# A change to a kernel

A Trainium2 kernel in Tile for eight cores. Each change is traced through the code before it is run; then its result is given, and at the end why.

## The inputs

From the reference program:

~~~python
kernel_name = 'mk_prb_d1_jaxref_r4_78d7f6'
_drawn_inputs = setup_float32
def setup_float32(seed: int=0):
    np.random.seed(seed)
    _w = jnp.asarray
    def _L0_attn_setup():
        import jax, jax.numpy as jnp
        import numpy as np
        D_MODEL = 256
        D_STATE = 16
        D_CONV = 4
        EXPAND = 2
        D_INNER = D_MODEL * EXPAND
        B_SZ = 2
        SEQ = 1024
        key = jax.random.key(0)
        ks = jax.random.split(key, 11)
        rn = lambda i, shape, scale=1.0: jax.random.normal(ks[i], shape, jnp.float32) * scale
        return {'x': rn(0, (B_SZ, SEQ, D_MODEL)), 'W_in': rn(1, (D_MODEL, D_INNER), D_MODEL ** (-0.5)), 'b_in': rn(2, (D_INNER,), 0.01), 'conv_w': rn(3, (D_INNER, 1, D_CONV), 0.1), 'conv_b': rn(4, (D_INNER,), 0.01), 'A': rn(5, (D_STATE, D_STATE), 0.1), 'Bp': rn(6, (D_STATE,)), 'Cp': rn(7, (D_STATE,)), 'Dp': rn(8, (1,)), 'W_out': rn(9, (D_INNER, D_MODEL), D_INNER ** (-0.5)), 'b_out': rn(10, (D_MODEL,), 0.01)}
    _L0_attn_in = _L0_attn_setup()
    def _L0_ffn_setup():
        import jax, jax.numpy as jnp
        import numpy as np
        NUM_HEADS = 16
        TOP_K = 2
        key = jax.random.key(0)
        ks = jax.random.split(key, 5)
        B, S, D, E = (4, 512, 256, 8)
        scale = 0.02
        return {'x': jax.random.normal(ks[0], (B, S, D), dtype=jnp.float32), 'W_qkv': jax.random.normal(ks[1], (D, 3 * D), dtype=jnp.float32) * scale, 'b_qkv': jnp.zeros((3 * D,), dtype=jnp.float32), 'W_gate': jax.random.normal(ks[2], (D, E), dtype=jnp.float32) * scale, 'b_gate': jnp.zeros((E,), dtype=jnp.float32), 'W_experts': jax.random.normal(ks[3], (E, D, D), dtype=jnp.float32) * scale, 'b_experts': jnp.zeros((E, D), dtype=jnp.float32)}
    _L0_ffn_in = _L0_ffn_setup()
    _d = {'L0_attn_x': _L0_attn_in['x'], 'L0_attn_W_in': _L0_attn_in['W_in'], 'L0_attn_b_in': _L0_attn_in['b_in'], 'L0_attn_conv_w': _L0_attn_in['conv_w'], 'L0_attn_conv_b': _L0_attn_in['conv_b'], 'L0_attn_A': _L0_attn_in['A'], 'L0_attn_Bp': _L0_attn_in['Bp'], 'L0_attn_Cp': _L0_attn_in['Cp'], 'L0_attn_Dp': _L0_attn_in['Dp'], 'L0_attn_W_out': _L0_attn_in['W_out'], 'L0_attn_b_out': _L0_attn_in['b_out'], 'L0_ffn_W_qkv': _L0_ffn_in['W_qkv'], 'L0_ffn_b_qkv': _L0_ffn_in['b_qkv'], 'L0_ffn_W_gate': _L0_ffn_in['W_gate'], 'L0_ffn_b_gate': _L0_ffn_in['b_gate'], 'L0_ffn_W_experts': _L0_ffn_in['W_experts'], 'L0_ffn_b_experts': _L0_ffn_in['b_experts']}
    _x0 = _d['L0_attn_x']
    _d['L0_attn_x'] = jax.random.normal(jax.random.fold_in(jax.random.key(0), 1), (8, 512, 256), dtype=_x0.dtype)
    del _x0
    return _d
def setup_float32(seed=0):
    import zlib
    import numpy as np
    out = dict(_drawn_inputs(seed))
    spreads = {'L0_ffn_b_qkv': (0.0, 0.1),
     'L0_ffn_b_gate': (0.0, 0.273),
     'L0_ffn_b_experts': (0.0, 0.361)}
    factors = {'L0_attn_b_in': 8.0, 'L0_attn_b_out': 6.082, 'L0_ffn_W_qkv': 4.433}
    for name, (base, spread) in spreads.items():
        noise = np.random.default_rng([zlib.crc32(name.encode()), seed]).standard_normal(out[name].shape)
        drawn = base * np.exp(spread * noise) if base else spread * noise
        out[name] = jnp.asarray(drawn.astype(out[name].dtype))
    for name, factor in factors.items():
        out[name] = (out[name] * factor).astype(out[name].dtype)
    return out
def setup_inputs():
    return {k: jnp.asarray(v).astype(jnp.bfloat16) for k, v in setup_float32(0).items()}
~~~

## The kernel

This version passes the check below. Lines that stand in the diff are not repeated here, as marked.

~~~python
import concourse.bass as bass
import concourse.tile as tile
from concourse import mybir
from concourse.libnrt import PhysicalAddress, get_dma_mask_from_physical, logical_to_physical_core_id
BF = mybir.dt.bfloat16
F32 = mybir.dt.float32
ALU = mybir.AluOpType
AF = mybir.ActivationFunctionType
AX = mybir.AxisListType
ENG = mybir.EngineType
ALL = ("core_a", "core_b", "hbm")
def input_shard_spec():
    return {"L0_attn_x": (ALL, None, None)}
def kernel(tc: tile.TileContext, ins: dict, outs: list) -> None:
    nc = tc.nc
    with (
        tc.sbuf_pool(name="const", bufs=1) as cp,
        tc.sbuf_pool(name="work", bufs=2) as wp,
        tc.sbuf_pool(name="pt", bufs=14) as ptp,
# ... lines 20 to 26 stand in the diff
    ts = bass.ts
    with tc.collective(replica_groups=[list(range(8))], shared_outs=[e[:] for e in every], sems=4) as cc:
        for arm in tc.SwitchCoreId([ENG.Pool, ENG.SP], n=128):
            rank = arm.logical % 8
            base = arm.logical - rank
            dst = PhysicalAddress.from_phys(logical_to_physical_core_id(base))
            if rank == 0:
                cc.wait_entry_barrier(synchronizes=[e[:] for e in every])
                total = 0
                for r in range(1, 8):
                    m = get_dma_mask_from_physical(logical_to_physical_core_id(base + r), dst.phys)
                    total += bin(m).count("1")
                for s in range(4):
                    nc.sync.dma_start(out=out[0, ts(s, 128), :], in_=o_sb[s][:])
                    cc.wait_inc(cc.sems[s], total, acquire=[every[s][:]])
                    nc.sync.dma_start(out=out[1:8, ts(s, 128), :].rearrange("r p d -> p r d"), in_=every[s][:])
            else:
                mask = get_dma_mask_from_physical(int(arm) % 128, dst.phys)
# ... lines 45 to 50 stand in the diff
    kp = nc.dram_tensor("kp_scratch", [1, 640], BF)
    cd = nc.dram_tensor("c_scratch", [32, 128], BF)
    x = ins["L0_attn_x"]
    x_sb = cp.tile([128, 4, 256], BF, name="x_sb")
    xv = x[0, :, :].rearrange("(s p) d -> p s d", p=128)
    nc.sync.dma_start(out=x_sb[:, 0:2, :], in_=xv[:, 0:2, :])
    nc.scalar.dma_start(out=x_sb[:, 2:4, :], in_=xv[:, 2:4, :])
    a_bf = cp.tile([16, 32], BF, name="a_bf")
    A = ins["L0_attn_A"]
    nc.scalar.dma_start(out=a_bf[:, 0:16], in_=A[:, :])
    nc.scalar.dma_start(out=a_bf[:, 16:32], in_=A[:, :].rearrange("i j -> j i"))
    wqkv = cp.tile([128, 2, 768], BF, name="wqkv")
    wv = ins["L0_ffn_W_qkv"][:, :].rearrange("(c p) n -> p c n", p=128)
    nc.sync.dma_start(out=wqkv[:, :, 0:512], in_=wv[:, :, 0:512])
    bq_bf = cp.tile([128, 6], BF, name="bq_bf")
    nc.sync.dma_start(out=bq_bf[:], in_=ins["L0_ffn_b_qkv"][:].rearrange("(c p) -> p c", p=128))
    bc_bf = cp.tile([16, 2], BF, name="bc_bf")
    nc.sync.dma_start(out=bc_bf[:, 0:1], in_=ins["L0_attn_Bp"][:].unsqueeze(1))
    nc.sync.dma_start(out=bc_bf[:, 1:2], in_=ins["L0_attn_Cp"][:].unsqueeze(1))
    nc.sync.dma_start(out=wqkv[:, :, 512:768], in_=wv[:, :, 512:768])
    wones = cp.tile([128, 512], BF, name="wones")
    V.memset(wones[:], 1.0)
    ones = wones[:, 0:128]
    dum = cp.tile([128, 1], F32, name="dum")
    V.memset(dum[:], 0.0)
    zk = cp.tile([1, 128], BF, name="zk")
    V.memset(zk[:], 0.0)
    eps = cp.tile([128, 1], F32, name="eps")
    V.memset(eps[:], 1e-5)
    S.activation(out=dum[:], in_=dum[:], func=AF.Sqrt)
    ident = cp.tile([128, 128], BF, name="ident")
    P.affine_select(out=ident[:], in_=ones, pattern=[[-1, 128]], base=0, channel_multiplier=1,
                    compare_op=ALU.is_equal, fill=0.0)
    wg = cp.tile([128, 2, 8], BF, name="wg")
    P.dma_start(out=wg[:], in_=ins["L0_ffn_W_gate"][:, :].rearrange("(c p) n -> p c n", p=128))
    bg = cp.tile([128, 8], BF, name="bg")
    P.dma_start(out=bg[:], in_=ins["L0_ffn_b_gate"][:].unsqueeze(0).broadcast_to([128, 8]))
    ones_f = cp.tile([128, 4, 2], F32, name="ones_f")
    P.memset(ones_f[:], 1.0)
    blk = cp.tile([128, 4, 2], F32, name="blk")
    P.affine_select(out=blk[:], in_=ones_f[:], pattern=[[-32, 4], [-16, 2]], base=0, channel_multiplier=1,
                    compare_op=ALU.is_ge, fill=0.0)
    P.affine_select(out=blk[:], in_=blk[:], pattern=[[32, 4], [16, 2]], base=15, channel_multiplier=-1,
                    compare_op=ALU.is_ge, fill=0.0)
    vext = cp.tile([128, 4, 16, 17], BF, name="vext")
    P.memset(vext[:, :, :, 16:17], 1.0)
    S0 = cp.tile([16, 32], F32, name="S0")
    X = cp.tile([16, 16], F32, name="Xall")
    Y = cp.tile([16, 32], F32, name="Yall")
    P.tensor_copy(out=X[:, 0:1], in_=bc_bf[:, 0:1])
    P.tensor_copy(out=Y[:, 0:1], in_=bc_bf[:, 1:2])
    nc.sync.dma_start(out=kp[0:1, 0:128], in_=zk[:])
    d_bf = cp.tile([1, 1], BF, name="d_bf")
    nc.sync.dma_start(out=d_bf[:], in_=ins["L0_attn_Dp"][:].unsqueeze(1))
    cw_bf = cp.tile([128, 4, 4], BF, name="cw_bf")
    nc.sync.dma_start(out=cw_bf[:], in_=ins["L0_attn_conv_w"][:, 0, :].rearrange("(c p) j -> p c j", p=128))
    cb_bf = cp.tile([128, 4, 2], BF, name="cb_bf")
    nc.sync.dma_start(out=cb_bf[:, :, 0], in_=ins["L0_attn_conv_b"][:].rearrange("(c p) -> p c", p=128))
    nc.sync.dma_start(out=cb_bf[:, :, 1], in_=ins["L0_attn_b_in"][:].rearrange("(c p) -> p c", p=128))
    win = cp.tile([128, 2, 512], BF, name="win")
    nc.sync.dma_start(out=win[:], in_=ins["L0_attn_W_in"][:, :].rearrange("(c p) n -> p c n", p=128))
    wex = cp.tile([128, 8, 2, 256], BF, name="wex")
    for e2 in range(2):
# ... lines 114 to 144 stand in the diff
    rstd = cp.tile([128, 4], F32, name="rstd")
    xn = cp.tile([128, 4, 256], BF, name="xn")
    xnT = cp.tile([128, 2, 512], BF, name="xnT")
    for h in range(2):
        for s in (2 * h, 2 * h + 1):
            V.bn_stats(out=st6[:, s, :], in_=x_sb[:, s, :])
        for s in (2 * h, 2 * h + 1):
            V.bn_aggr(out=mv[:, s, :], in_=st6[:, s, :])
        S.activation(out=rstd[:, ts(h, 2)], in_=mv[:, ts(h, 2), 1], func=AF.Sqrt, bias=eps[:])
    S.activation(out=dum[:], in_=dum[:], func=AF.Exp)
    S.activation(out=S0[:], in_=a_bf[:], func=AF.Tanh)
    for h in range(2):
        V.reciprocal(out=rstd[:, ts(h, 2)], in_=rstd[:, ts(h, 2)])
        for s in (2 * h, 2 * h + 1):
            V.tensor_scalar(out=xn[:, s, :], in0=x_sb[:, s, :], scalar1=mv[:, s, 0:1], scalar2=rstd[:, s:s + 1],
                            op0=ALU.subtract, op1=ALU.mult)
    for h in range(2):
        tp = scp.tile([128, 2, 2, 128], BF, name="tp", tag="sc")
        for si in range(2):
            for c in range(2):
                T.transpose(out=tp[:, c, si, :], in_=xn[:, h * 2 + si, ts(c, 128)], identity=ident[:])
        dummy(2 - h)
        V.tensor_copy(out=xnT[:, :, ts(h, 256)], in_=tp[:].rearrange("p c s t -> p c (s t)"))
    mk = cp.tile([128, 2], F32, name="mk")
    bq = cp.tile([128, 6], F32, name="bq")
    V.tensor_reduce(out=mk[:], in_=blk[:].rearrange("p g e -> p e g"), axis=AX.X, op=ALU.add)
    V.tensor_copy(out=bq[:], in_=bq_bf[:])
# ... lines 172 to 220 stand in the diff
    gm = cp.tile([128, 4, 8], F32, name="gm")
    gi = cp.tile([128, 4, 8], mybir.dt.uint32, name="gi")
    gf = cp.tile([128, 4, 2], F32, name="gf")
    ge = cp.tile([128, 4, 8], F32, name="ge")
    sel = cp.tile([128, 4, 2, 8], F32, name="sel")
    gs = cp.tile([128, 4], F32, name="gs")
    cmb = cp.tile([128, 8, 4], BF, name="cmb")
    io_i = cp.tile([128, 8], mybir.dt.int32, name="io_i")
# ... lines 229 to 266 stand in the diff
    P.memset(upad[:, :, 0:8], 0.0)
    P.memset(brow[:], 0.0)
    P.memset(cT[:], 0.0)
    P.memset(cT[0:32, :], 1.0)
    jrev = cp.tile([128, 128], BF, name="jrev")
    P.affine_select(out=jrev[:], in_=ones, pattern=[[1, 128]], base=-127, channel_multiplier=1,
                    compare_op=ALU.is_equal, fill=0.0)
    nc.sync.dma_start(out=brow[0:8, :], in_=ins["L0_ffn_b_experts"][:, :])
    nc.sync.dma_start(out=brow[8:9, :], in_=ins["L0_attn_b_out"][:].unsqueeze(0))
    nc.sync.dma_start(out=brow[9:10, :], in_=ins["L0_ffn_b_qkv"][512:768].unsqueeze(0))
    cw = cp.tile([128, 4, 4], F32, name="cw")
# ... lines 278 to 424 stand in the diff
~~~

## The check

Each version is built for the chip and then run in the instruction-level simulator with its race detector on. The run must end, and the outputs must be finite and agree with the reference within bounds. A version can fail by a data race, a semaphore race, a deadlock, NaN or inf, wrong values, a read of memory that it has not written, or a refusal by the build. The simulator fills memory that was never written with NaN and refuses most reads of bytes that still belong to an earlier tile. Tile gives a tile its slot at its first write; tiles of one tag take their slots in the order in which the code first writes them, while other ready work may be reordered; a deadlock over slots is found when the kernel is built.

## Change 1, to the kernel above

~~~diff
--- before.py
+++ after.py
@@ -20,7 +20,7 @@
         tc.psum_pool(name="sc", bufs=5) as scp,
         tc.psum_pool(name="mm", bufs=1) as mmp,
     ):
-        if True:
+        with tc.manual_schedule(engines={ENG.PE, ENG.Activation, ENG.DVE, ENG.Pool, ENG.SP}):
             o_sb, every = _body(tc, nc, ins, cp, wp, ptp, scp, mmp)
             _gather(tc, nc, outs[0], o_sb, every)
 def _gather(tc, nc, out, o_sb, every):
@@ -45,6 +45,50 @@
                 for s in range(4):
                     cc.remote_dma(every[s][:, rank - 1, :], o_sb[s][:], remote_sem=cc.sems[s],
                                   pid=dst.pnc, routing_id=dst.rid, dma_engine_mask=mask)
+POOL_CONV = (0,)
+class _Stage:
+    def __init__(self, name, engs, fn, deps, alloc, free, prio, bonus, lag):
+        self.name, self.engs, self.fn, self.deps = name, engs, fn, deps
+        self.alloc, self.free, self.prio, self.bonus, self.lag = alloc, free, prio, bonus, lag
+    def run(self):
+        self.fn(self.eng, self.bank)
+def _order(stages, clock, banks):
+    clock, banks = dict(clock), dict(banks)
+    lat = 0.12
+    done, order, todo = {}, [], list(stages)
+    holder = {h: b for b, h in banks.items() if isinstance(h, str)}
+    while todo:
+        best = None
+        for t in todo:
+            if any(d not in done for d in t.deps):
+                continue
+            bank, ready = None, 0.0
+            if t.alloc:
+                free = [(at, b) for b, at in banks.items() if not isinstance(at, str)]
+                if not free:
+                    continue
+                ready, bank = min(free)
+            for eng, cost in t.engs.items():
+                at = max([clock[eng], ready] + [done[d][0] + (lat if done[d][1] != eng else 0.06) for d in t.deps])
+                key = (at - t.bonus + (cost if len(t.engs) > 1 else 0.0) * 0.5, t.prio)
+                if at <= clock[eng] + t.bonus:
+                    key = (clock[eng], t.prio)
+                if best is None or key < best[0]:
+                    best = (key, t, eng, cost, at, bank)
+        _, t, eng, cost, at, bank = best
+        t.eng, t.bank = eng, bank
+        end = at + cost
+        clock[eng] = end
+        done[t.name] = (end + t.lag, eng)
+        if t.alloc:
+            holder[t.alloc] = bank
+            banks[bank] = t.alloc
+        if t.free:
+            banks[holder.pop(t.free)] = end + lat
+        t.at = at
+        order.append(t)
+        todo.remove(t)
+    return order
 def _body(tc, nc, ins, cp, wp, ptp, scp, mmp):
     ts = bass.ts
     V, P, S, T = nc.vector, nc.gpsimd, nc.scalar, nc.tensor
@@ -114,31 +158,12 @@
         nc.sync.dma_start(out=wex[:, ts(e2, 4), :, :],
                           in_=ins["L0_ffn_W_experts"][ts(e2, 4), :, :].rearrange("e (c p) n -> p e c n", p=128))
     wout = cp.tile([128, 4, 256], BF, name="wout")
-    def general(shape, dt=F32, tag="gen"):
-        return mmp.tile(shape, dt, name=tag, tag=tag)
-    warm = general([128, 512], tag="acc")
+    def general(shape, dt=F32, bank=0):
+        return mmp.tile(shape, dt, name=f"b{bank}", tag=f"b{bank}")
+    warm = general([128, 512], bank=2)
     def dummy(n):
         for _ in range(n):
             T.matmul(warm[:, 0:256], lhsT=ones, rhs=wones[:, 0:256], start=True, stop=True)
-    st = {"S": S0}
-    def chain(step, tag="acc"):
-        small = general([16, 64], tag=tag)
-        sc_ = st["S"]
-        PW, PT = sc_[:, 0:16], sc_[:, 16:32]
-        if step < 8:
-            T.matmul(small[:, 0:16], lhsT=PT, rhs=PW, start=True, stop=True)
-            T.matmul(small[:, 16:32], lhsT=PW, rhs=PT, start=True, stop=True)
-        n = 2 ** step if step < 4 else 2 ** (step - 4)
-        if step < 4:
-            T.matmul(small[:, 32:32 + n], lhsT=PT, rhs=X[:, 0:n], start=True, stop=True)
-        else:
-            T.matmul(small[:, 32:32 + n], lhsT=PW, rhs=Y[:, 0:n], start=True, stop=True)
-        if step < 8:
-            s2 = cp.tile([16, 32], F32, name=f"S{step + 1}")
-            V.tensor_copy(out=s2[:], in_=small[:, 0:32])
-            st["S"] = s2
-        dst = X if step < 4 else Y
-        V.tensor_copy(out=dst[:, n:2 * n], in_=small[:, 32:32 + n])
     dummy(18)
     st6 = cp.tile([128, 4, 6], F32, name="st6")
     mv = cp.tile([128, 4, 2], F32, name="mv")
@@ -172,49 +197,82 @@
     qT = [cp.tile([128, 512], BF, name=f"qT{m}") for m in range(2)]
     kT = [[cp.tile([128, 512], BF, name=f"kT{m}{e}") for e in range(2)] for m in range(2)]
     qk_ps = {}
-    def qk_mm(m):
-        ps = qk_ps[m] = (general([128, 512], tag="gen"), general([128, 512], tag="moe"))
+    def qk_mm(m, w, bank):
+        ps = qk_ps[m, w] = general([128, 512], bank=bank)
         for h in range(2):
-            for w in (1, 0):
-                for c in range(2):
-                    T.matmul(ps[w][:, ts(h, 256)], lhsT=wqkv[:, c, w * 256 + m * 128:w * 256 + (m + 1) * 128],
-                             rhs=xnT[:, c, ts(h, 256)], start=(c == 0), stop=(c == 1))
+            for c in range(2):
+                T.matmul(ps[:, ts(h, 256)], lhsT=wqkv[:, c, w * 256 + m * 128:w * 256 + (m + 1) * 128],
+                         rhs=xnT[:, c, ts(h, 256)], start=(c == 0), stop=(c == 1))
+    def bias_evac(eng, out, ps, bias):
+        if eng == "ACT":
+            S.activation(out=out, in_=ps, func=AF.Identity, bias=bias)
+        else:
+            V.tensor_scalar(out=out, in0=ps, scalar1=bias, scalar2=None, op0=ALU.add)
+    def q_evac(m, eng):
+        bias_evac(eng, qT[m][:], qk_ps[m, 0][:], bq[:, m:m + 1])
     def k_evac(m, e):
-        V.tensor_scalar(out=kT[m][e][:], in0=qk_ps[m][1][:], scalar1=bq[:, 2 + m:3 + m],
+        V.tensor_scalar(out=kT[m][e][:], in0=qk_ps[m, 1][:], scalar1=bq[:, 2 + m:3 + m],
                         scalar2=mk[:, e:e + 1], op0=ALU.add, op1=ALU.mult)
+    st = {"S": S0}
+    stages = []
+    def add(name, eng, cost, fn, deps=(), alloc=None, free=None, prio=50, bonus=0.0, lag=0.0):
+        stages.append(_Stage(name, eng if isinstance(eng, dict) else {eng: cost}, fn, tuple(deps), alloc, free, prio,
+                             bonus, lag))
     t_att = cp.tile([128, 4, 256], F32, name="t_att")
-    pts = {}
-    def batch(k):
+    pts, units, accs = {}, {}, {}
+    def scores(k):
         s, m, e = k // 4, (k // 2) % 2, k % 2
-        units = [scp.tile([128, 4, 128], F32, name="s_ps", tag="sc") for _ in range(4)]
+        for r in range(4):
+            units[k, r] = scp.tile([128, 4, 128], F32, name="s_ps", tag="sc")
         for kt in range(4):
             for r in range(4):
-                T.matmul(units[r][:, kt, :], lhsT=kT[m][e][32 * r:32 * r + 32, ts(kt, 128)],
+                T.matmul(units[k, r][:, kt, :], lhsT=kT[m][e][32 * r:32 * r + 32, ts(kt, 128)],
                          rhs=qT[m][32 * r:32 * r + 32, ts(s, 128)], start=True, stop=True)
+    def exps(k, r):
+        pt = pts[k, r] = ptp.tile([128, 4, 128], BF, name="pt")
+        S.activation(out=pt[:], in_=units.pop((k, r))[:], func=AF.Exp, scale=0.25)
+    def pv(i, e, bank):
+        m = i % 2
+        if e == 0:
+            accs[i] = general([128, 8, 17], bank=bank)
+        acc = accs[i]
         for r in range(4):
-            pt = ptp.tile([128, 4, 128], BF, name="pt")
-            S.activation(out=pt[:], in_=units[r][:], func=AF.Exp, scale=0.25)
-            pts[4 * k + r] = pt
-    def pv(i):
+            pt = pts.pop((2 * i + e, r))
+            hl = 2 * r + e
+            for kt in range(4):
+                T.matmul(acc[:, hl, :], lhsT=pt[:, kt, :], rhs=vext[:, kt, m * 8 + hl, :],
+                         start=(kt == 0), stop=(kt == 3))
+    def norm(i):
         s, m = i // 2, i % 2
-        acc = general([128, 8, 17], tag="acc")
-        for e in range(2):
-            for r in range(4):
-                pt = pts.pop(8 * i + 4 * e + r)
-                hl = 2 * r + e
-                for kt in range(4):
-                    T.matmul(acc[:, hl, :], lhsT=pt[:, kt, :], rhs=vext[:, kt, m * 8 + hl, :],
-                             start=(kt == 0), stop=(kt == 3))
+        acc = accs.pop(i)
         rc = wp.tile([128, 8], F32, name="rc")
         V.reciprocal(out=rc[:], in_=acc[:, :, 16])
         V.tensor_tensor(out=t_att[:, s, ts(m, 128)].rearrange("p (h d) -> p h d", d=16),
                         in0=acc[:, :, 0:16], in1=rc[:].unsqueeze(2).to_broadcast([128, 8, 16]), op=ALU.mult)
-    tasks = []
-    def task(cost, slot=0):
-        def deco(f):
-            tasks.append((cost, slot, f))
-            return f
-        return deco
+    add("k01", "DVE", 0.72, lambda e, b: k_evac(0, 1), free="k0", prio=5)
+    add("q1mm", "PE", 0.55, lambda e, b: qk_mm(1, 0, b), alloc="q1", prio=10)
+    add("k1mm", "PE", 0.55, lambda e, b: qk_mm(1, 1, b), alloc="k1", prio=10)
+    add("q1", {"ACT": 0.57, "DVE": 0.66}, 0, lambda e, b: q_evac(1, e), ["q1mm"], free="q1", prio=10)
+    add("k10", "DVE", 0.72, lambda e, b: k_evac(1, 0), ["k1mm"], prio=10)
+    add("k11", "DVE", 0.72, lambda e, b: k_evac(1, 1), ["k1mm", "k10"], free="k1", prio=20)
+    for k in range(16):
+        kk = ("", "k01", "k10", "k11")[k % 4]
+        deps = [kk] if kk else []
+        if (k // 2) % 2:
+            deps.append("q1")
+        if k:
+            deps.append(f"E{k - 1}.2")
+        if k == 0:
+            deps.append("start")
+        add(f"S{k}", "PE", 0.48, lambda e, b, k=k: scores(k), deps, prio=0, bonus=0.3)
+        for r in range(4):
+            add(f"E{k}.{r}", "ACT", 0.478, lambda e, b, k=k, r=r: exps(k, r), [f"S{k}"], prio=2, bonus=0.1)
+    for i in range(8):
+        for e_ in range(2):
+            deps = ["V0", "V1", f"E{2 * i + e_}.3"] + ([f"P{i}.0"] if e_ else [])
+            add(f"P{i}.{e_}", "PE", 0.43, lambda e, b, i=i, e_=e_: pv(i, e_, b), deps,
+                alloc=None if e_ else f"acc{i}", prio=40 if i < 7 else 3)
+        add(f"N{i}", "DVE", 0.35, lambda e, b, i=i: norm(i), [f"P{i}.1"], free=f"acc{i}", prio=8)
     cbc = cp.tile([128, 8, 512], BF, name="cbc")
     xc = [[cp.tile([128, 2, 256], BF, name=f"xc{h}{e}") for e in range(8)] for h in range(2)]
     g = cp.tile([128, 4, 8], F32, name="g")
@@ -229,38 +287,45 @@
     io_f = cp.tile([128, 8], F32, name="io_f")
     P.iota(io_i[:], pattern=[[1, 8]], base=0, channel_multiplier=0)
     P.tensor_copy(out=io_f[:], in_=io_i[:])
-    qk_mm(0)
-    S.activation(out=qT[0][:], in_=qk_ps[0][0][:], func=AF.Identity, bias=bq[:, 0:1])
-    k_evac(0, 0)
-    chain(0)
-    batch(0)
-    k_evac(0, 1)
-    lg = general([128, 4, 8])
-    for s in range(4):
-        for c in range(2):
-            T.matmul(lg[:, s, :], lhsT=xnT[:, c, ts(s, 128)], rhs=wg[:, c, :], start=(c == 0), stop=(c == 1))
-    V.tensor_tensor(out=g[:], in0=lg[:], in1=bg[:].unsqueeze(1).to_broadcast([128, 4, 8]), op=ALU.add)
-    chain(1)
-    for s in range(4):
-        V.max(out=gm[:, s, :], in_=g[:, s, :])
-    V.tensor_tensor(out=ge[:], in0=g[:], in1=gm[:, :, 0:1].to_broadcast([128, 4, 8]), op=ALU.subtract)
-    S.activation(out=ge[:], in_=ge[:], func=AF.Exp)
-    qk_mm(1)
-    chain(2)
-    S.activation(out=qT[1][:], in_=qk_ps[1][0][:], func=AF.Identity, bias=bq[:, 1:2])
-    k_evac(1, 0)
-    batch(1)
-    chain(3)
-    for s in range(4):
-        V.max_index(out=gi[:, s, :], in_max=gm[:, s, :], in_values=g[:, s, :])
-    V.tensor_copy(out=gf[:], in_=gi[:, :, 0:2])
-    V.tensor_tensor(out=sel[:], in0=gf[:].unsqueeze(3).to_broadcast([128, 4, 2, 8]),
-                    in1=io_f[:].unsqueeze(1).unsqueeze(1).to_broadcast([128, 4, 2, 8]), op=ALU.is_equal)
-    V.tensor_reduce(out=gs[:], in_=ge[:], axis=AX.X, op=ALU.add)
-    V.reciprocal(out=gs[:], in_=gs[:])
-    V.tensor_tensor(out=ge[:], in0=ge[:], in1=gs[:].unsqueeze(2).to_broadcast([128, 4, 8]), op=ALU.mult)
-    V.tensor_tensor(out=sel[:, :, 0, :], in0=sel[:, :, 0, :], in1=sel[:, :, 1, :], op=ALU.add)
-    V.tensor_tensor(out=cmb[:].rearrange("p e s -> p s e"), in0=ge[:], in1=sel[:, :, 0, :], op=ALU.mult)
+    def gate_mm(b):
+        lg = st["lg"] = general([128, 4, 8], bank=b)
+        for s in range(4):
+            for c in range(2):
+                T.matmul(lg[:, s, :], lhsT=xnT[:, c, ts(s, 128)], rhs=wg[:, c, :], start=(c == 0), stop=(c == 1))
+    def gate_max():
+        V.tensor_tensor(out=g[:], in0=st["lg"][:], in1=bg[:].unsqueeze(1).to_broadcast([128, 4, 8]), op=ALU.add)
+        for s in range(4):
+            V.max(out=gm[:, s, :], in_=g[:, s, :])
+        V.tensor_tensor(out=ge[:], in0=g[:], in1=gm[:, :, 0:1].to_broadcast([128, 4, 8]), op=ALU.subtract)
+    def gate_top2():
+        for s in range(4):
+            V.max_index(out=gi[:, s, :], in_max=gm[:, s, :], in_values=g[:, s, :])
+        V.tensor_copy(out=gf[:], in_=gi[:, :, 0:2])
+        V.tensor_tensor(out=sel[:], in0=gf[:].unsqueeze(3).to_broadcast([128, 4, 2, 8]),
+                        in1=io_f[:].unsqueeze(1).unsqueeze(1).to_broadcast([128, 4, 2, 8]), op=ALU.is_equal)
+        V.tensor_tensor(out=sel[:, :, 0, :], in0=sel[:, :, 0, :], in1=sel[:, :, 1, :], op=ALU.add)
+    def gate_comb():
+        V.tensor_reduce(out=gs[:], in_=ge[:], axis=AX.X, op=ALU.add)
+        V.reciprocal(out=gs[:], in_=gs[:])
+        V.tensor_tensor(out=ge[:], in0=ge[:], in1=gs[:].unsqueeze(2).to_broadcast([128, 4, 8]), op=ALU.mult)
+        V.tensor_tensor(out=cmb[:].rearrange("p e s -> p s e"), in0=ge[:], in1=sel[:, :, 0, :], op=ALU.mult)
+    def c_tr(b):
+        cps = st["cps"] = general([32, 128], BF, bank=b)
+        T.transpose(out=cps[:], in_=cmb[:].rearrange("p e s -> p (e s)"), identity=ident[:])
+    def c_out():
+        csb = cp.tile([32, 128], BF, name="csb")
+        V.tensor_copy(out=csb[:], in_=st["cps"][:])
+        nc.sync.dma_start(out=cd[:, :], in_=csb[:])
+        nc.sync.dma_start(out=cbc[:].rearrange("p e t -> p (e t)"),
+                          in_=cd[:, :].rearrange("r t -> (r t)").unsqueeze(0).broadcast_to([128, 4096]))
+        nc.sync.dma_start(out=cT[0:8, :], in_=cd[:, :].rearrange("(e s) t -> e (s t)", e=8))
+    add("lg", "PE", 0.35, lambda e, b: gate_mm(b), alloc="lg", prio=6)
+    add("gmax", "DVE", 0.75, lambda e, b: gate_max(), ["lg"], free="lg", prio=7)
+    add("gexp", "ACT", 0.12, lambda e, b: S.activation(out=ge[:], in_=ge[:], func=AF.Exp), ["gmax"], prio=1)
+    add("gtop", "DVE", 0.75, lambda e, b: gate_top2(), ["gmax"], prio=15)
+    add("gcmb", "DVE", 0.6, lambda e, b: gate_comb(), ["gtop", "gexp"], prio=15)
+    add("ctr", "PE", 0.15, lambda e, b: c_tr(b), ["gcmb"], alloc="cps", prio=4)
+    add("cout", "DVE", 0.15, lambda e, b: c_out(), ["ctr"], free="cps", prio=4, lag=7.5)
     brow = cp.tile([128, 256], BF, name="brow")
     cT = cp.tile([128, 512], BF, name="cT")
     upad = cp.tile([128, 4, 520], BF, name="upad")
@@ -278,147 +343,164 @@
     cb = cp.tile([128, 4, 2], F32, name="cb")
     V.tensor_copy(out=cb[:], in_=cb_bf[:])
     V.tensor_copy(out=cw[:], in_=cw_bf[:])
-    def c_task():
-        cps = general([32, 128], BF)
-        T.transpose(out=cps[:], in_=cmb[:].rearrange("p e s -> p (e s)"), identity=ident[:])
-        csb = cp.tile([32, 128], BF, name="csb")
-        V.tensor_copy(out=csb[:], in_=cps[:])
-        nc.sync.dma_start(out=cd[:, :], in_=csb[:])
-        nc.sync.dma_start(out=cbc[:].rearrange("p e t -> p (e t)"),
-                          in_=cd[:, :].rearrange("r t -> (r t)").unsqueeze(0).broadcast_to([128, 4096]))
-        nc.sync.dma_start(out=cT[0:8, :], in_=cd[:, :].rearrange("(e s) t -> e (s t)", e=8))
-        nc.sync.dma_start(out=wout[:], in_=ins["L0_attn_W_out"][:, :].rearrange("(c p) n -> p c n", p=128))
-    def v_task(s2):
-        ps = general([128, 2, 256], tag="moe")
+    def v_mm(s2, b):
+        ps = st["v", s2] = general([128, 2, 256], bank=b)
         for si in range(2):
             for c in range(2):
                 T.matmul(ps[:, si, :], lhsT=xnT[:, c, ts(s2 * 2 + si, 128)], rhs=wqkv[:, c, 512:768],
                          start=(c == 0), stop=(c == 1))
-        V.tensor_copy(out=vext[:, 2 * s2:2 * s2 + 2, :, 0:16], in_=ps[:].rearrange("p s (h d) -> p s h d", d=16))
+    def v_evac(s2):
+        V.tensor_copy(out=vext[:, 2 * s2:2 * s2 + 2, :, 0:16],
+                      in_=st["v", s2][:].rearrange("p s (h d) -> p s h d", d=16))
+    for s2 in range(2):
+        add(f"Vmm{s2}", "PE", 0.53, lambda e, b, s2=s2: v_mm(s2, b), alloc=f"V{s2}", prio=30)
+        add(f"V{s2}", "DVE", 0.6, lambda e, b, s2=s2: v_evac(s2), [f"Vmm{s2}"], free=f"V{s2}", prio=30)
+    def chain_mm(step, b):
+        ps = st["ch"] = general([16, 64], bank=b)
+        PW, PT = st["S"][:, 0:16], st["S"][:, 16:32]
+        if step < 8:
+            T.matmul(ps[:, 0:16], lhsT=PT, rhs=PW, start=True, stop=True)
+            T.matmul(ps[:, 16:32], lhsT=PW, rhs=PT, start=True, stop=True)
+        n = 2 ** (step % 4) if step < 8 else 16
+        if step < 4:
+            T.matmul(ps[:, 32:32 + n], lhsT=PT, rhs=X[:, 0:n], start=True, stop=True)
+        else:
+            T.matmul(ps[:, 32:32 + n], lhsT=PW, rhs=Y[:, 0:n], start=True, stop=True)
+    def chain_cp(step):
+        ps = st["ch"]
+        n = 2 ** (step % 4) if step < 8 else 16
+        if step < 8:
+            s2 = st["S"] = cp.tile([16, 32], F32, name=f"S{step + 1}")
+            V.tensor_copy(out=s2[:], in_=ps[:, 0:32])
+        dst = X if step < 4 else Y
+        V.tensor_copy(out=dst[:, n:2 * n], in_=ps[:, 32:32 + n])
+    def k_mm(b):
+        st["kps"] = general([32, 16], bank=b)
+        T.matmul(st["kps"][:], lhsT=Y[:], rhs=X[:], start=True, stop=True)
+    def k_out():
+        kf = cp.tile([32, 16], F32, name="kf")
+        V.tensor_copy(out=kf[:], in_=st["kps"][:])
+        V.tensor_tensor(out=kf[0:1, 0:1], in0=kf[0:1, 0:1], in1=d_bf[:], op=ALU.add)
+        kb = cp.tile([32, 16], BF, name="kb")
+        V.tensor_scalar(out=kb[:], in0=kf[:], scalar1=0.5, scalar2=None, op0=ALU.mult)
+        nc.scalar.dma_start(out=kp[0:1, 128:640].rearrange("a (j i) -> (a j) i", i=16), in_=kb[:])
+        hk = st["hk"] = cp.tile([128, 512], BF, name="hk")
+        src = kp[0:1, 0:512]
+        nc.sync.dma_start(out=hk[:], in_=bass.AP(tensor=src.tensor, offset=1, ap=[[1, 128], [1, 512]]))
+    for i in range(9):
+        add(f"cm{i}", "PE", 0.16, lambda e, b, i=i: chain_mm(i, b), [f"cc{i - 1}"] if i else ["start"], alloc=f"ch{i}",
+            prio=1, lag=0.1)
+        add(f"cc{i}", "DVE", 0.17, lambda e, b, i=i: chain_cp(i), [f"cm{i}"], free=f"ch{i}", prio=1)
+    add("km", "PE", 0.1, lambda e, b: k_mm(b), ["cc8"], alloc="km", prio=1, lag=0.1)
+    add("ko", "DVE", 0.35, lambda e, b: k_out(), ["km"], free="km", prio=1, lag=5.2)
+    G = cp.tile([128, 512], BF, name="G")
+    def g_mm(b):
+        st["g"] = general([128, 512], bank=b)
+        T.matmul(st["g"][:], lhsT=jrev[:], rhs=st["hk"][:], start=True, stop=True)
+    add("gm", "PE", 0.27, lambda e, b: g_mm(b), ["ko"], alloc="gm", prio=35)
+    add("G", "DVE", 0.6, lambda e, b: V.tensor_copy(out=G[:], in_=st["g"][:]), ["gm"], free="gm", prio=12)
     yc = {}
     vc = [cp.tile([128, 512], BF, name=f"vc{c}") for c in range(4)]
     vn = cp.tile([128, 4, 512], BF, name="vn")
-    def u_task(c):
-        ps = general([128, 512])
+    yT = [cp.tile([128, 512], BF, name=f"yT{c}") for c in range(4)]
+    def u_mm(c, b):
+        ps = st["u", c] = general([128, 512], bank=b)
         for k in range(2):
             T.matmul(ps[:], lhsT=win[:, k, ts(c, 128)], rhs=xnT[:, k, :], start=(k == 0), stop=(k == 1))
-        if c < 2:
-            S.activation(out=upad[:, c, 8:520], in_=ps[:], func=AF.Identity, bias=cb[:, c, 1:2])
+    def conv_v(c, j):
+        if j == 0:
+            yc[c] = cp.tile([128, 512], F32, name=f"yconv{c}")
+            V.tensor_scalar(out=yc[c][:], in0=upad[:, c, 5:517], scalar1=cw[:, c, 0:1], scalar2=cb[:, c, 0:1],
+                            op0=ALU.mult, op1=ALU.add)
         else:
-            V.tensor_scalar(out=upad[:, c, 8:520], in0=ps[:], scalar1=cb[:, c, 1:2], scalar2=None, op0=ALU.add)
-    def conv(c, eng, steps):
-        if 0 in steps:
-            yc[c] = wp.tile([128, 512], F32, name="yconv" if eng is V else "yconvp")
-        y = yc[c]
-        if 0 in steps:
-            eng.tensor_scalar(out=y[:], in0=upad[:, c, 5:517], scalar1=cw[:, c, 0:1], scalar2=cb[:, c, 0:1],
-                              op0=ALU.mult, op1=ALU.add)
-        for j in range(1, 4):
-            if j not in steps:
-                continue
-            if eng is P:
-                t = wp.tile([128, 512], F32, name="tconv")
-                P.tensor_scalar(out=t[:], in0=upad[:, c, 5 + j:517 + j], scalar1=cw[:, c, j:j + 1], scalar2=1.0,
-                                op0=ALU.mult, op1=ALU.mult)
-                P.tensor_tensor(out=y[:] if j < 3 else vc[c][:], in0=t[:], in1=y[:], op=ALU.add)
-                continue
-            eng.scalar_tensor_tensor(out=y[:] if j < 3 else vc[c][:], in0=upad[:, c, 5 + j:517 + j],
-                                   scalar=cw[:, c, j:j + 1], in1=y[:], op0=ALU.mult, op1=ALU.add)
-    def tr_task(c):
-        ps = general([128, 4, 128], BF)
+            V.scalar_tensor_tensor(out=yc[c][:] if j < 3 else vc[c][:], in0=upad[:, c, 5 + j:517 + j],
+                                   scalar=cw[:, c, j:j + 1], in1=yc[c][:], op0=ALU.mult, op1=ALU.add)
+    def conv_p(c, j):
+        if j == 0:
+            yc[c] = cp.tile([128, 512], F32, name=f"yconv{c}")
+            P.tensor_scalar(out=yc[c][:], in0=upad[:, c, 5:517], scalar1=cw[:, c, 0:1], scalar2=cb[:, c, 0:1],
+                            op0=ALU.mult, op1=ALU.add)
+        else:
+            t = wp.tile([128, 512], F32, name="tconv")
+            P.tensor_scalar(out=t[:], in0=upad[:, c, 5 + j:517 + j], scalar1=cw[:, c, j:j + 1], scalar2=1.0,
+                            op0=ALU.mult, op1=ALU.mult)
+            P.tensor_tensor(out=yc[c][:] if j < 3 else vc[c][:], in0=t[:], in1=yc[c][:], op=ALU.add)
+    def tr_mm(c, b):
+        ps = st["t", c] = general([128, 4, 128], BF, bank=b)
         for a in range(4):
             T.transpose(out=ps[:, a, :], in_=vc[c][:, ts(a, 128)], identity=ident[:])
-        V.tensor_copy(out=vn[:, :, ts(c, 128)], in_=ps[:])
-    G = cp.tile([128, 512], BF, name="G")
-    def kfin():
-        small = general([32, 16], tag="moe")
-        T.matmul(small[:], lhsT=Y[:], rhs=X[:], start=True, stop=True)
-        kf = cp.tile([32, 16], F32, name="kf")
-        V.tensor_copy(out=kf[:], in_=small[:])
-        V.tensor_tensor(out=kf[0:1, 0:1], in0=kf[0:1, 0:1], in1=d_bf[:], op=ALU.add)
-        kb = cp.tile([32, 16], BF, name="kb")
-        V.tensor_scalar(out=kb[:], in0=kf[:], scalar1=0.5, scalar2=None, op0=ALU.mult)
-        nc.sync.dma_start(out=kp[0:1, 128:640].rearrange("a (j i) -> (a j) i", i=16), in_=kb[:])
-        hk = cp.tile([128, 512], BF, name="hk")
-        src = kp[0:1, 0:512]
-        nc.sync.dma_start(out=hk[:], in_=bass.AP(tensor=src.tensor, offset=1, ap=[[1, 128], [1, 512]]))
-        st["hk"] = hk
-    def g_task():
-        gps = general([128, 512])
-        T.matmul(gps[:], lhsT=jrev[:], rhs=st["hk"][:], start=True, stop=True)
-        V.tensor_copy(out=G[:], in_=gps[:])
-    yT = [cp.tile([128, 512], BF, name=f"yT{c}") for c in range(4)]
-    def z_task(c):
-        ps = general([128, 512])
+    def z_mm(c, b):
+        ps = st["z", c] = general([128, 512], bank=b)
         for a in range(4):
             T.matmul(ps[:, 128 * a:512], lhsT=vn[:, a, ts(c, 128)], rhs=G[:, 0:512 - 128 * a],
                      start=(a == 0), stop=(a == 3), skip_group_check=True)
-        th = wp.tile([128, 512], F32, name="th")
-        S.activation(out=th[:], in_=ps[:], func=AF.Tanh)
-        V.scalar_tensor_tensor(out=yT[c][:], in0=th[:], scalar=1.0, in1=ps[:], op0=ALU.add, op1=ALU.mult)
+    def z_tanh(c):
+        th = st["th", c] = wp.tile([128, 512], F32, name="th")
+        S.activation(out=th[:], in_=st["z", c][:], func=AF.Tanh)
+    for c in range(4):
+        pool = c in POOL_CONV
+        add(f"um{c}", "PE", 0.53, lambda e, b, c=c: u_mm(c, b), alloc=f"u{c}", prio=16 + c)
+        add(f"u{c}", {"ACT": 0.62, "DVE": 0.66}, 0,
+            lambda e, b, c=c: bias_evac(e, upad[:, c, 8:520], st["u", c][:], cb[:, c, 1:2]), [f"um{c}"],
+            free=f"u{c}", prio=16 + c)
+        for j in range(4):
+            deps = [f"u{c}"] if j == 0 else [f"cv{c}.{j - 1}"]
+            if pool:
+                add(f"cv{c}.{j}", "POOL", 0.75 if j == 0 else 2.0, lambda e, b, c=c, j=j: conv_p(c, j), deps, prio=10 + c)
+            else:
+                add(f"cv{c}.{j}", "DVE", 0.46 if j == 0 else 0.67, lambda e, b, c=c, j=j: conv_v(c, j), deps, prio=20 + c)
+        add(f"tm{c}", "PE", 0.28, lambda e, b, c=c: tr_mm(c, b), [f"cv{c}.3"], alloc=f"t{c}", prio=32)
+        add(f"t{c}", "DVE", 0.33, lambda e, b, c=c: V.tensor_copy(out=vn[:, :, ts(c, 128)], in_=st["t", c][:]),
+            [f"tm{c}"], free=f"t{c}", prio=9)
+        add(f"zm{c}", "PE", 0.66, lambda e, b, c=c: z_mm(c, b), [f"t{c}", "G"], alloc=f"z{c}", prio=34)
+        add(f"th{c}", "ACT", 0.478, lambda e, b, c=c: z_tanh(c), [f"zm{c}"], prio=1)
+        add(f"y{c}", "DVE", 0.6, lambda e, b, c=c: V.scalar_tensor_tensor(
+            out=yT[c][:], in0=st["th", c][:], scalar=1.0, in1=st["z", c][:], op0=ALU.add, op1=ALU.mult), [f"th{c}"],
+            free=f"z{c}", prio=9)
     base = [cp.tile([128, 256], F32, name=f"base{s}") for s in range(4)]
+    o_sb = [cp.tile([128, 256], BF, name=f"o_sb{s}") for s in range(4)]
+    every = [cp.tile([128, 7, 256], BF, name=f"every{s}") for s in range(4)]
     def moe_mul(h, e, eng):
-        eng.tensor_tensor(out=xc[h][e][:], in0=xnT[:, :, ts(h, 256)],
-                          in1=cbc[:, e, ts(h, 256)].unsqueeze(1).to_broadcast([128, 2, 256]), op=ALU.mult)
-    mo = {}
-    def moe_mm(s, part, last):
-        if part == 0:
-            mo[s] = general([128, 256], tag="moe")
-        half = mo[s][:]
+        (V if eng == "DVE" else P).tensor_tensor(
+            out=xc[h][e][:], in0=xnT[:, :, ts(h, 256)],
+            in1=cbc[:, e, ts(h, 256)].unsqueeze(1).to_broadcast([128, 2, 256]), op=ALU.mult)
+    def moe_mm(s, part, b):
         h, si = s // 2, s % 2
         if part == 0:
-            T.matmul(half, lhsT=cT[:, ts(s, 128)], rhs=brow[:], start=True, stop=False, skip_group_check=True)
+            st["m", s] = general([128, 256], bank=b)
+        ps = st["m", s]
         for e in range(4 * part, 4 * part + 4):
             for c in range(2):
-                T.matmul(half, lhsT=xc[h][e][:, c, ts(si, 128)], rhs=wex[:, e, c, :], start=False,
-                         stop=(last and e == 7 and c == 1), skip_group_check=True)
-        if last and part == 1:
-            V.tensor_tensor(out=base[s][:], in0=half, in1=x_sb[:, s, :], op=ALU.add)
-    def wout_mm(s, accumulate):
-        half = (mo[s] if accumulate else general([128, 256], tag="moe"))[:]
+                T.matmul(ps[:], lhsT=xc[h][e][:, c, ts(si, 128)], rhs=wex[:, e, c, :],
+                         start=(e == 0 and c == 0), stop=False)
+        if part == 1:
+            T.matmul(ps[:], lhsT=cT[:, ts(s, 128)], rhs=brow[:], start=False, stop=True)
+    def wout_mm(s, b):
+        ps = st["w", s] = general([128, 256], bank=b)
         for c in range(4):
-            T.matmul(half, lhsT=yT[c][:, ts(s, 128)], rhs=wout[:, c, :], start=(c == 0 and not accumulate),
-                     stop=(c == 3), skip_group_check=True)
-        V.tensor_tensor(out=base[s][:], in0=half, in1=x_sb[:, s, :] if accumulate else base[s][:], op=ALU.add)
-    o_sb = [cp.tile([128, 256], BF, name=f"o_sb{s}") for s in range(4)]
-    every = [cp.tile([128, 7, 256], BF, name=f"every{s}") for s in range(4)]
-    def final(s):
-        V.tensor_tensor(out=o_sb[s][:], in0=t_att[:, s, :], in1=base[s][:], op=ALU.add)
-    def muls(h, es, eng):
-        for e in es:
-            moe_mul(h, e, eng)
-    def seq(slot, *fs):
-        for f in fs:
-            task(0, slot)(f)
-    seq(1, lambda: chain(4), c_task, lambda: u_task(0), lambda: conv(0, P, range(4)), lambda: k_evac(1, 1),
-        lambda: chain(5))
-    seq(2, lambda: u_task(1), lambda: v_task(0), lambda: chain(6), lambda: conv(1, P, range(4)), lambda: v_task(1),
-        lambda: chain(7))
-    seq(3, lambda: u_task(2), lambda: chain(8, "moe"))
-    seq(4, kfin, lambda: u_task(3), lambda: conv(2, V, range(4)))
-    seq(5, lambda: conv(3, V, range(4)))
-    seq(6, lambda: tr_task(2), lambda: muls(0, range(8), V), g_task)
-    seq(7, lambda: moe_mm(0, 0, True), lambda: tr_task(3), lambda: tr_task(0))
-    seq(8, lambda: z_task(2), lambda: moe_mm(0, 1, True))
-    seq(9, lambda: muls(1, range(0, 8), P), lambda: tr_task(1), lambda: moe_mm(1, 0, True), lambda: z_task(3))
-    seq(10, lambda: z_task(0), lambda: moe_mm(1, 1, True))
-    seq(11, lambda: z_task(1), lambda: moe_mm(2, 0, False))
-    seq(12, lambda: moe_mm(2, 1, False), lambda: wout_mm(2, True), lambda: wout_mm(0, False))
-    seq(13, lambda: wout_mm(1, False), lambda: (final(0), final(1)), lambda: moe_mm(3, 0, False))
-    seq(14, lambda: moe_mm(3, 1, False), lambda: wout_mm(3, True))
-    run = 0
-    done_pv = 0
-    tasks.sort(key=lambda t: t[1])
-    for k in range(1, 16):
-        if k > 1:
-            batch(k)
-        if k >= 3 and k % 2 == 1:
-            pv(done_pv)
-            done_pv += 1
-        while run < len(tasks) and tasks[run][1] <= k:
-            tasks[run][2]()
-            run += 1
-    final(2)
-    pv(done_pv)
-    final(3)
+            T.matmul(ps[:], lhsT=yT[c][:, ts(s, 128)], rhs=wout[:, c, :], start=(c == 0), stop=(c == 3))
+    def accum(s, key, first):
+        V.tensor_tensor(out=base[s][:], in0=st[key, s][:], in1=x_sb[:, s, :] if first else base[s][:], op=ALU.add)
+    for h in range(2):
+        for e_ in range(8):
+            add(f"x{h}.{e_}", {"DVE": 0.335, "POOL": 1.107}, 0, lambda e, b, h=h, e_=e_: moe_mul(h, e_, e),
+                ["cout"], prio=25 + h)
+    for s in range(4):
+        h = s // 2
+        add(f"M{s}.0", "PE", 1.05, lambda e, b, s=s: moe_mm(s, 0, b), [f"x{h}.{i}" for i in range(4)], alloc=f"m{s}",
+            prio=60 + s)
+        add(f"M{s}.1", "PE", 1.18, lambda e, b, s=s: moe_mm(s, 1, b), [f"M{s}.0"] + [f"x{h}.{i}" for i in range(4, 8)],
+            prio=33)
+        add(f"B{s}", "DVE", 0.335, lambda e, b, s=s: accum(s, "m", True), [f"M{s}.1"], free=f"m{s}", prio=9)
+        add(f"W{s}", "PE", 0.53, lambda e, b, s=s: wout_mm(s, b), [f"B{s}"] + [f"y{c}" for c in range(4)], alloc=f"w{s}", prio=50)
+        add(f"A{s}", "DVE", 0.335, lambda e, b, s=s: accum(s, "w", False), [f"W{s}", f"B{s}"], free=f"w{s}", prio=9)
+        add(f"F{s}", "DVE", 0.335, lambda e, b, s=s: V.tensor_tensor(
+            out=o_sb[s][:], in0=t_att[:, s, :], in1=base[s][:], op=ALU.add), [f"A{s}", f"N{2 * s}", f"N{2 * s + 1}"], prio=14)
+    qk_mm(0, 1, 1)
+    qk_mm(0, 0, 0)
+    q_evac(0, "ACT")
+    k_evac(0, 0)
+    add("start", "PE", 0.0, lambda e, b: None, prio=0, lag=0.1)
+    for t in _order(stages, {"PE": 7.5, "ACT": 8.0, "DVE": 8.15, "POOL": 9.0}, {0: 8.0, 1: "k0", 2: 7.0}):
+        t.run()
     return o_sb, every
~~~

### Trace

**1. The hunks.**
- Lines 20-26: `if True:` becomes `tc.manual_schedule(...)` over PE, Activation, DVE, Pool and SP.
- Lines 45-50: adds `_Stage` and `_order`, a greedy list scheduler run in Python. It models engine clocks and three PSUM banks.
- Lines 114-144: `general` now takes tags `b0`, `b1`, `b2`; `chain` is removed.
- Lines 172-220: splits the q/k matmuls and evacuations, and adds stages S (scores), E (exp, tag `pt`), P (PV) and N (norm).
- Lines 229-266: gate stages, and `c_out` in place of the body of `c_task`.
- Lines 278-424: V, chain, `k_out`, conv, z, MoE and `wout` become stages, followed by `_order(...)` and `t.run()`.

**2. Do the PSUM tags fit?** Tags sc (5 bufs) plus `b0`, `b1` and `b2` (1 buf each) make 8 banks of 2 KiB. `[128, 512]` F32 is 2048 bytes, exactly one bank, and `[128, 8, 17]` F32 is 544 bytes. All eight banks are used and none is exceeded.

**3. Can `_order` itself run dry?** It fails if no stage is eligible. Each holder (`k0`, `q1`, `k1`, `lg`, `cps`, `V*`, `ch*`, `km`, `gm`, `u*`, `t*`, `z*`, `m*`, `w*`, `acc*`) is freed by a stage that needs no further bank, directly or through such stages. For `acc{i}`, `P{i}.1` needs `E{2i+1}.3`. The `k1mm` and `q1mm` matmuls behind it have low prio numbers and no deps, so they come early. The scheduler ends with a complete order.

**4. Does that order respect the `pt` slots?** `ptp` has `bufs=14`. Each `exps(k, r)` takes one tile, and `pv` reads it. `_order` knows banks only; nothing in it counts `pt` tiles. E0 to E2 take 12, E3.0 and E3.1 make 14, and `E3.2` is the 15th. It needs the slot of `pt(0,0)`, which is released by the r=0 matmuls of `P0.0`. So where does `P0.0` stand on PE?

**5. What must precede `P0.0`.** Its deps are `V0`, `V1` and `E0.3`. `Vmm0` and `Vmm1` have prio 30 and need a bank. `um0` to `um3` have no deps, also need a bank, have prio 16 to 19 and the same `min(free)`. They always win the tie, so both Vmm stages come after `um3`. The first chain steps (prio 1) and `lg`, `q1mm`, `k1mm`, `ctr` also take banks first.

**6. First trips of `_order`, clocks 7.5 / 8.0 / 8.15 / 9.0.**
- PE: `start`; S0 7.66-8.14; cm0 to 8.30 (bank 2); lg to 8.65 (bank 0). Bank 1 is freed by k01 (8.15-8.87) at 8.99, so q1mm runs 8.99-9.54.
- ACT: E0.0 8.26, E0.1 8.74, E0.2 9.22, E0.3 9.69-10.17.
- DVE: cc0 8.87-9.04, gmax to 9.79, q1 to 10.45.
- PE: cm1 to 9.70; S1 9.81-10.29 (E0.2 plus 0.12); k1mm to 10.84; cm2 to 11.00; um0 to 11.53.

**7. Middle trips.**
- DVE: cc1, gtop to 11.37, cc2, k10 to 12.26, cc3, gcmb to 13.03, k11 to 13.75.
- ACT: E1.0 10.41 through E1.3 12.33, then u0 to 12.95.
- PE: cm3 11.66, S2 12.38-12.86, cm4 to 13.02, um1 13.07-13.60, ctr 13.87, cm5 14.04.
- ACT: E2.0 12.98 through E2.3 14.89.
- PE: S3 14.53-15.01, cm6, um2 15.17-15.70, cm7, um3 15.86-16.39, cm8 at 16.52.

**8. The critical trip.** E3.0 runs from 15.13, E3.1 from 15.61 and E3.2 from 16.09 to 16.57 in the model. S4 depends on `E3.2`, with prio 0 and bonus 0.3, and is placed at about 16.69. At that point neither Vmm has been placed. From `um3` onward, two Vmm of 0.53 and a DVE evacuation of 0.6 are still owed, so `P0.0` cannot come before about 18. The gap exceeds a microsecond, so small slips in this hand arithmetic do not reverse it. PE order is therefore S4, then later `P0.0`.

**9. Is S4 really blocked by E3.2?** Tag sc has 5 slots. S3 holds tiles 12 to 15, and S4 takes 16 to 19. Tile 16 reuses the slot freed by E2.3, and 17, 18 and 19 need E3.0, E3.1 and E3.2 to have read theirs. The loop `for r in range(4)` writes `units[k, 3]` in its first `kt` pass. So S4 waits for E3.2, E3.2 waits for a `pt` slot, and that slot waits for `P0.0`, queued behind S4. The Trainium skill's PSUM page says matmuls start and complete in program order, so PE cannot overtake. Does reordering rescue it? `manual_schedule` lists both PE and Activation, so the printed intent is that the given order stands. The earlier version traced `pv(0)` after `batch(3)` too, but with no such fixed order, and before `batch(4)`. This is a cycle.

**10. Removed lines: who writes `wout`?** The old `c_task` held `nc.sync.dma_start(out=wout[:], in_=ins["L0_attn_W_out"]...)`. The new `c_out` writes `csb`, `cd`, `cbc` and `cT[0:8]` only. No other printed line names `L0_attn_W_out`, and the hunks cover every omitted line. `wout_mm` reads `rhs=wout[:, c, :]`, a tile without a writer. This is a second certain fault, met in stages W0 to W3, long after S4.

**11. Remaining places.**
- `chain_mm` step 8 uses n=16 and Y columns 0:16, and `chain_cp` then writes Y columns 16:32; PW from step 7 exists.
- `moe_mm` starts at e=0, c=0 and stops with the `cT`/`brow` matmul, one group per bank.
- The conv on Pool and `moe_mul` touch SBUF only, as GpSimd requires.
- `kp` is written on the scalar queue and read on sync after it; Tile tracks that DRAM dependency.
- The bias on ACT uses `[128, 1]` slices, which are legal pointer operands.

**12. Weighing.** Two faults stand. The missing `wout` load leaves `wout_mm` reading a tile that nothing writes. The slot cycle E3.2, `P0.0`, S4 closes earlier in the schedule, and slot deadlocks are found at build. The forecast is a deadlock, with the unwritten read as the runner-up.

Verdict before the run: it deadlocks (chance of passing: 2 in 100).

### Result

The version deadlocked.

~~~text
concourse.bass_interp.DeadlockException: Deadlock detected!
Tile pt_529 (needed by I-530, InstActivation from kernel.py::233) is waiting for a slot of tag 'pt' (without tag= or offset=, a tile's tag is its name) of pool 'pt' (bufs=14); all of that tag's slots are held by pt_338, pt_349, pt_365, pt_387, pt_395, pt_409, pt_417, pt_424, pt_459, pt_465, pt_481, pt_503, pt_510, pt_520.
Tile s_ps_538 (needed by I-542, InstMatmult from kernel.py::229) is waiting for a slot of tag 'sc' of pool 'sc' (bufs=5); all of that tag's slots are held by s_ps_485, s_ps_486, s_ps_535, s_ps_536, s_ps_537.
If the tiles on a line above must be live at the same time, raise bufs= for their tag or give some of them another tag.
Core 0, ins I-543, InstMatmult from kernel.py::229 deadlocked waiting for instruction I-542, InstMatmult from kernel.py::229 to start in instruction I-543
Core 0, ins I-544, InstMatmult from kernel.py::229 deadlocked waiting for instruction I-543, InstMatmult from kernel.py::229 to start in instruction I-544
Core 0, ins I-549, InstMatmult from kernel.py::229 deadlocked waiting for instruction I-545, InstMatmult from kernels/tile_own_9
~~~

## Trying a fix

Steps 8 and 9 found it: pt_529 is E3.2's tile, the 15th against bufs=14; s_ps_538 is S4's fourth, waiting for E3.2, and S4 precedes P0.0. With `bufs=64` each of the 64 tiles has a slot of its own. `th` is equally uncounted by `_order`; step 10's lost `wout` load is restored. The message is cut.

~~~diff
--- before.py
+++ after.py
@@ -17,5 +17,5 @@
         tc.sbuf_pool(name="const", bufs=1) as cp,
         tc.sbuf_pool(name="work", bufs=2) as wp,
-        tc.sbuf_pool(name="pt", bufs=14) as ptp,
+        tc.sbuf_pool(name="pt", bufs=64) as ptp,
         tc.psum_pool(name="sc", bufs=5) as scp,
         tc.psum_pool(name="mm", bufs=1) as mmp,
@@ -159,4 +159,5 @@
                           in_=ins["L0_ffn_W_experts"][ts(e2, 4), :, :].rearrange("e (c p) n -> p e c n", p=128))
     wout = cp.tile([128, 4, 256], BF, name="wout")
+    nc.sync.dma_start(out=wout[:], in_=ins["L0_attn_W_out"][:, :].rearrange("(c p) n -> p c n", p=128))
     def general(shape, dt=F32, bank=0):
         return mmp.tile(shape, dt, name=f"b{bank}", tag=f"b{bank}")
@@ -436,5 +437,5 @@
                      start=(a == 0), stop=(a == 3), skip_group_check=True)
     def z_tanh(c):
-        th = st["th", c] = wp.tile([128, 512], F32, name="th")
+        th = st["th", c] = cp.tile([128, 512], F32, name=f"th{c}")
         S.activation(out=th[:], in_=st["z", c][:], func=AF.Tanh)
     for c in range(4):
~~~

Sixteen batches of four make 64 `pt` tiles, so no exp waits for a slot; four `th` tiles remove the other uncounted reuse. Banks and `sc` slots are released by stages placed earlier. At 1 KiB per partition, `pt` takes 64 KiB; the other tiles sum to about 120 KiB, below the usable 208 KiB. The `wout` load gives W0 to W3 written data. What remains is a fault the deadlock hid, such as a race around the scratch DMAs. Chance of passing: 85 in 100.

The patched version passed the check.

The run confirms that the three edits together build and pass in the simulator; it was not run on a chip. The slots cure the deadlock with the stage order unchanged, and give up 50 KiB per partition. That 64 is the least count, that `th` had to move, or that `wout` would have failed was not tested alone. "the other uncounted reuse" is false: `rc` and `tconv` also rotate uncounted, each within one engine, and so does `sc`, whose slots only the dependency of `S{k}` on `E{k-1}.2` covers. `_order` still counts no `pt` tiles.

## Why change 1 failed

The rule: with the engine order fixed, the releasing reader that a tile past `bufs=` needs must not wait for that tile's writer, neither by its data nor by standing on its engine behind an instruction that waits for that writer. It follows from slots being freed by the last reader and from `manual_schedule` keeping the order that `_order` gives, which models engine clocks and three PSUM banks.

Before the change the same 14 slots sufficed: `pv(0)` was traced after `batch(3)` and before `batch(4)`, with no manual order.

On a chip. The build stops while the instructions are being ordered, so no program exists and nothing reaches a chip.

The trace in hindsight. Step 9 decided it, on the count in step 4 and the order in steps 5 to 8. The doubt whether `P0.0` might move ahead, argued in step 9 from "the printed intent", is settled: the build did not move it. Step 6 is wrong on one placement: with PE at 9.54, S1 could start at 9.81, inside its bonus of 0.3, so its prio 0 puts it before cm1 (prio 1). cm1 then ends at about 10.45, gtop comes before cc1, and cm2 comes after um0, so the chain's places and several times in steps 6 and 7 are off, and the times in step 8 rest on them. S4 still stands before `P0.0`, as the message bears out. Step 10's missing `wout` load is real in the printed diff, but the deadlocked run never reached it. The patched version issues that load after `wout` is created, so no run shows what its absence alone would bring.

To carry over. When a change fixes the engine order with a home-made scheduler, check the slots of every rotating tag that it does not count. For each such tag, take the tiles past `bufs=`, starting with the first, and see that the releasing reader does not stand behind an instruction that waits for that tile's writer.
